# A change to a kernel

A Trainium2 kernel in raw Bass. Each change is traced through the code before it is run; then its result is given, and at the end why.

## The inputs

The reference program's inputs, by name, type and shape:

~~~text
x: float32 [8, 512, 512]
ctx_768: float32 [8, 512, 384]
L0_xattn_Wv: float32 [256, 512]
L0_xattn_bv: float32 [256]
L0_xattn_Wt: float32 [256, 384]
L0_xattn_bt: float32 [256]
L0_ffn_w1: float32 [2048, 512]
L0_ffn_conv_w: float32 [2048, 1, 3]
L0_ffn_conv_b: float32 [2048]
L0_ffn_w2: float32 [512, 2048]
L1_xattn_w_q: float32 [512, 512]
L1_xattn_b_q: float32 [512]
L1_xattn_w_k: float32 [384, 512]
L1_xattn_b_k: float32 [512]
L1_xattn_w_v: float32 [384, 512]
L1_xattn_b_v: float32 [512]
L1_xattn_w_o: float32 [512, 512]
L1_xattn_b_o: float32 [512]
L1_ffn_W_r: float32 [512, 512]
L1_ffn_W_k: float32 [512, 512]
L1_ffn_W_v: float32 [512, 512]
L1_ffn_mu_r: float32 [512]
L1_ffn_mu_k: float32 [512]
~~~

## The kernel

This version passes the check below. Parts that the changes do not touch are left out, as marked.

~~~python
from contextlib import ExitStack
import numpy as np
import concourse.bass as bass
from concourse import mybir
F32 = mybir.dt.float32
F16 = mybir.dt.float16
BF16 = mybir.dt.bfloat16
ALU = mybir.AluOpType
ACT = mybir.ActivationFunctionType
AX = mybir.AxisListType
P = 128
B, S, D = 8, 512, 512
DC, H0, F = 384, 256, 2048
NH, DH = 16, 32
TT = S // P
KD, KC, KH, KF = D // P, DC // P, H0 // P, F // P
NG = 4
EPS_LN = 1e-5
EPS_DEN = 1e-8
ROUND = 1.5 * 2.0 ** 23
WS = 64.0
MROW = 3 * DH
MS = 64.0
class Tally:
    def __init__(self, sem, per, by=1, credited=None):
# ... lines 26 to 36 stand in the diff
            wq_d, bq_d, wk_d, bk_d, wvv_d, bvv_d, wo_d, bo_d, wr_d, wkk_d, wvo_d, mur_d, muk_d, out_d):
    with ExitStack() as ctx:
        X = ctx.enter_context(nc.sbuf_tensor("X", [P, B * TT * D], F32))
        ident = ctx.enter_context(nc.sbuf_tensor("ident", [P, P], F32))
        ones = ctx.enter_context(nc.sbuf_tensor("ones", [P, P], F32))
        mhalf = ctx.enter_context(nc.sbuf_tensor("mhalf", [P, TT], F32))
        banks = [ctx.enter_context(nc.psum_tensor(f"bank{i}", [P, 512], F32)) for i in range(8)]
        def tile(b, q):
            return X[:, bass.ds(b * (TT * D) + q * D, D)]
        wsum = ctx.enter_context(nc.sbuf_tensor("wsum", [P, 2 * B], F32))
        env = dict(nc=nc, wsum=wsum, X=X, ident=ident, ones=ones, mhalf=mhalf, banks=banks, tile=tile)
        with ExitStack() as ffn:
            raw = [ffn.enter_context(nc.sbuf_tensor(n, [P, KD * F], F32)) for n in ("w1raw", "w2raw")]
            cosine_attention(env, x_d, ctx_d, wv_d, bv_d, wt_d, bt_d, raw, w1_d, w2_d)
            ternary_ffn(env, raw, w1_d, cw_d, cb_d, w2_d)
        softmax_attention(env, ctx_d, wq_d, bq_d, wk_d, bk_d, wvv_d, bvv_d, wo_d, bo_d)
        channel_mix(env, wr_d, wkk_d, wvo_d, mur_d, muk_d, out_d)
# ... lines 54 to 59 left out
def norm_tools(env, a, sem, tally, load=None, parts=False):
    nc, X, tile = env["nc"], env["X"], env["tile"]
    st, mv, ve, rstd, z = a["st"], a["mv"], a["ve"], a["rstd"], a["z"]
    s_st, s_mv, s_ve, s_rstd, s_z, s_T = (tally(n, per) for n, per in
                                          (("st", TT), ("mv", TT), ("ve", 1), ("rstd", 1), ("z", TT), ("T", KD)))
    def stats(e, b, q):
        if load is not None and q == 0:
            load.wait(e, b, 1)
        e.bn_stats(st[:, q, :], tile(b, q)).then_inc(s_st.sem, 1)
# ... lines 69 to 72 left out
    def normalise(e, b):
        s_rstd.wait(e, b, 1)
        s_T.wait(e, b, 0)
        for q in range(TT):
            e.tensor_scalar(z[:, q, :], tile(b, q), mv[:, q, 0:1], rstd[:, q:q + 1],
                            ALU.subtract, ALU.mult).then_inc(s_z.sem, 1)
# ... lines 79 to 83 left out
    def pool(e, b):
        s_mv.wait(e, b, TT)
        s_z.wait(e, b, 0)
        e.tensor_scalar(ve[:, :], mv[:, :, 1], EPS_LN, None, ALU.add).then_inc(s_ve.sem, 1)
        s_ve.wait(e, b, 1)
        e.tensor_tensor(rstd[:, :], ve[:, :], env["mhalf"][:, :], ALU.pow).then_inc(s_rstd.sem, 1)
    def chunk(e, b, c, bank, src=None):
        for q in range(TT):
            last = e.transpose(bank[:, q * P:(q + 1) * P], (src or z)[:, q, c * P:(c + 1) * P], env["ident"][:, :])
        last.then_inc(s_T.sem, 1)
    def tensor(e, b, T, free, ready=None, src=None):
        (ready or s_z).wait(e, b, TT)
# ... lines 96 to 101 left out
def load_split(items, s_raw, s_hi, s_lo):
# ... lines 103 to 105 left out
    def scalar(e, which=range(len(items))):
        for n in which:
            src, stage, hi, lo = items[n]
            e.wait_ge(s_raw[n], 16)
            e.activation(hi, stage, ACT.Copy, scale=WS).then_inc(s_hi, 1)
    def vector(e, which=range(len(items))):
        for n in which:
            src, stage, hi, lo = items[n]
            e.wait_ge(s_hi, n + 1)
            e.scalar_tensor_tensor(lo, stage, WS, hi, ALU.mult, ALU.subtract).then_inc(s_lo, 1)
# ... lines 116 to 119 left out
def cosine_attention(env, x_d, ctx_d, wv_d, bv_d, wt_d, bt_d, raw, w1_d, w2_d):
    nc, X, tile, banks, ident, ones = (env[k] for k in ("nc", "X", "tile", "banks", "ident", "ones"))
    with ExitStack() as ctx:
        sb = lambda n, shape, dt=F32: ctx.enter_context(nc.sbuf_tensor("a_" + n, shape, dt))
        sem = lambda n: ctx.enter_context(nc.semaphore("a_" + n))
        a = dict(st=sb("st", [P, TT, 6]), mv=sb("mv", [P, TT, 2]), ve=sb("ve", [P, TT]), rstd=sb("rstd", [P, TT]),
                 z=sb("z", [P, TT, D]))
        zh, zl = sb("zh", [P, KD, S], F16), sb("zl", [P, KD, S], F16)
        cf, ch, cl = sb("cf", [P, KC, S]), sb("ch", [P, KC, S], F16), sb("cl", [P, KC, S], F16)
# ... lines 129 to 138 left out
        tally = lambda n, per, by=1: Tally(sem(n), per, by, credited)
# ... lines 140 to 142 left out
        s_zh, s_zl = tally("zh", KD), tally("zl", KD)
        s_ch, s_cl = tally("ch", 1), tally("cl", 1)
# ... lines 145 to 149 left out
        stats, moments, normalise, ln_p, chunk, ln_t, s_T, s_z, s_rstd = norm_tools(env, a, sem, tally, s_x, parts=True)
# ... lines 151 to 158 left out
        def _(e):
# ... lines 160 to 165 left out
            def body(b):
# ... lines 167 to 169 left out
                s_cl.wait(e, b, 0)
# ... lines 171 to 174 left out
        def _(e):
            e.memset(ident[:, :], 0.0).then_inc(s_const, 1)
            e.memset(ones[:, :], 1.0).then_inc(s_const, 1)
# ... lines 178 to 181 left out
            def context(b):
                s_ch.wait(e, b, 1)
                e.tensor_tensor(cl[:, :, :], cf[:, :, :], ch[:, :, :], ALU.subtract).then_inc(s_cl.sem, 1)
# ... lines 185 to 189 left out
            def add(b):
# ... lines 191 to 204 left out
        def _(e):
# ... lines 206 to 219 left out
            def context(b):
                s_cf.wait(e, b, 1)
                s_proj.wait(e, b, KH - 2 * KH)
                e.activation(ch[:, :, :], cf[:, :, :], ACT.Copy).then_inc(s_ch.sem, 1)
# ... lines 224 to 252 left out
        def _(e):
            def low(b, c):
                s_zh.wait(e, b, c + 1)
                e.tensor_tensor(zl[:, c, :], T[c % 2][:, :], zh[:, c, :], ALU.subtract).then_inc(s_zl.sem, 1)
# ... lines 257 to 268 left out
            def reciprocals(b):
                s_w.wait(e, b, 0)
                s_root.wait(e, b, 1)
                e.reciprocal(rt[:, :], nt[:, :]).then_inc(s_rec.sem, 1)
                s_root.wait(e, b, 2)
                e.reciprocal(rv[:, :], nv[:, :]).then_inc(s_rec.sem, 1)
                s_rec.wait(e, b, 2)
# ... lines 276 to 319 left out
        def _(e):
            e.wait_ge(s_const, 4)
            def project(b):
                s_y.wait(e, b, 0)
                for i, m in enumerate(order):
# ... lines 325 to 330 left out
                    k, wh, wl, ih, il = (KD, wvh, wvl, zh, zl) if v else (KC, wth, wtl, ch, cl)
                    for c in range(k):
                        cols = slice(c * H0 + (m % KH) * P, c * H0 + (m % KH + 1) * P)
# ... lines 334 to 350 left out
            def dots(b, q):
                s_pl.wait(e, b, 2 * KH)
                s_y.wait(e, b, 0)
                for m in range(KH):
                    rows = slice(q * P, (q + 1) * P)
# ... lines 356 to 379 left out
def ternary_ffn(env, raw, w1_d, cw_d, cb_d, w2_d):
    nc, X, tile, banks, ident, ones = (env[k] for k in ("nc", "X", "tile", "banks", "ident", "ones"))
    with ExitStack() as ctx:
        sb = lambda n, shape, dt=F32: ctx.enter_context(nc.sbuf_tensor("f_" + n, shape, dt))
        sem = lambda n: ctx.enter_context(nc.semaphore("f_" + n))
        credited = []
        tally = lambda n, per, by=1: Tally(sem(n), per, by, credited)
# ... lines 387 to 389 left out
        zh, zl = sb("zh", [P, KD, S], F16), sb("zl", [P, KD, S], F16)
# ... lines 391 to 408 left out
        s_wd, s_ws, s_wp, s_wm, s_wt, s_wq, s_c = (sem(n) for n in ("wd", "ws", "wp", "wm", "wt", "wq", "c"))
        s_zh, s_zl = tally("zh", KD), tally("zl", KD)
# ... lines 411 to 421 left out
        s_o, s_res = tally("o", TT), tally("res", TT)
        stats, moments, normalise, ln_p, chunk, ln_t, s_T, s_z, s_rstd = norm_tools(env, a, sem, tally, parts=True)
# ... lines 424 to 463 left out
        def _(e):
# ... lines 465 to 468 left out
            def middle(b, j):
                s_g.wait(e, b, max(j - NY + 1, 0))
                s_h.wait(e, b, j + 1)
                e.activation(y[:, j % NY, :], HB[j % NHB][:, :], ACT.Identity, bias=cb[:, j:j + 1],
                             scale=cwm[:, 3 * j + 1:3 * j + 2]).then_inc(s_y.sem, 1)
            def late(b, j):
                s_c3.wait(e, b, j + 1 - NTP)
                e.activation(t[:, j % NTP, 0:S - 1], HB[j % NHB][:, 1:S], ACT.Copy,
                             scale=cwm[:, 3 * j + 2:3 * j + 3]).then_inc(s_t.sem, 1)
# ... lines 478 to 537 left out
        def _(e):
# ... lines 539 to 569 left out
            def low(b, c):
                s_zh.wait(e, b, c + 1)
                e.tensor_tensor(zl[:, c, :], T[c % 2][:, :], zh[:, c, :], ALU.subtract).then_inc(s_zl.sem, 1)
# ... lines 573 to 598 left out
            def scales(b):
# ... lines 600 to 607 left out
                e.tensor_scalar(s2[:, :], s2[:, :], 127.0, None, ALU.mult).then_inc(s_am2.sem, 1)
# ... lines 609 to 613 left out
            def residual(b, q):
                s_rs2.wait(e, b, 1)
                s_o.wait(e, b, q + 1)
                e.scalar_tensor_tensor(tile(b, q), OB[q % 2][:, :], rs2[:, q:q + 1], tile(b, q),
                                       ALU.mult, ALU.add).then_inc(s_res.sem, 1)
            def back(b):
                s_am2.wait(e, b, 2)
                s_res.wait(e, b, 0)
# ... lines 622 to 673 left out
            for j in range(SHARED, KF):
                e.tensor_tensor(g(j), g(j), s2b[:, :], ALU.mult).then_inc(s_end, 1)
            s_o.wait(e, B - 1, 0)
            for n, j in enumerate(range(SHARED, KF)):
                e.wait_ge(s_end, n + 1)
                e.tensor_scalar(gq[:, j, :], g(j), ROUND, ROUND, ALU.add, ALU.subtract).then_inc(s_ends, 1)
# ... lines 680 to 685 left out
        def _(e):
            def taken(b, n):
                s_c1.wait(e, b, n)
            def linear1(b):
                s_zl.wait(e, b, KD)
                for j in range(KF):
                    taken(b, max(j + 1 - NHB, 0))
                    for c in range(KD):
                        cols = slice(c * F + j * P, c * F + (j + 1) * P)
# ... lines 695 to 697 left out
            def maxima(b):
                s_pk.wait(e, b, s_pk.per)
# ... lines 700 to 703 left out
            def spread(b):
                s_dg.wait(e, b, TT)
                e.matmul(AB[:, :], ones[:, :], diag[:, :, :], start=True, stop=True).then_inc(s_bc.sem, 1)
            def linear2(b, q, tail=False):
# ... lines 708 to 712 left out
                s_res.wait(e, b, max(q - 1, 0))
                for j in range(KF):
                    last = e.matmul(OB[q % 2][:, :], gq[:, j, q * P:(q + 1) * P], w2q[:, j * D:(j + 1) * D],
                                    start=(j == 0), stop=(j == KF - 1))
                last.then_inc(s_o.sem, 1)
            def transposed(b, c):
# ... lines 719 to 721 left out
                else:
                    s_zl.wait(e, b, c - 1)
                chunk(e, b, c, T[c % 2])
            def step(b, first, ahead):
# ... lines 726 to 729 left out
                if not first:
# ... lines 731 to 733 left out
                    transposed(b + 1, 3)
                if not first:
                    linear2(b - 1, 1)
                maxima(b)
                if not first:
                    linear2(b - 1, 2)
                spread(b)
                if not first:
                    linear2(b - 1, 3)
            e.wait_ge(s_ws, 1)
            e.matmul(AB[:, 0:2], ones[:, :], wsum[:, :], start=True, stop=True).then_inc(s_wp, 1)
            ln_t(e, 0, T, s_zl, s_r2)
            e.wait_ge(s_wq, 1)
            steps(step, e)
# ... lines 748 to 758 stand in the diff
        credited = []
        tally = lambda n, per, by=1: Tally(sem(n), per, by, credited)
        z = sb("z", [P, TT, D])
        a = dict(st=sb("st", [P, TT, 6]), mv=sb("mv", [P, TT, 2]), ve=sb("ve", [P, TT]), rstd=sb("rstd", [P, TT]),
                 z=z)
        zh, zl = sb("zh", [P, KD, S], F16), sb("zl", [P, KD, S], F16)
        cf, ch, cl = sb("cf", [P, KC, S]), sb("ch", [P, KC, S], F16), sb("cl", [P, KC, S], F16)
        wh, wl = {}, {}
        for n, k in (("q", KD), ("k", KC), ("v", KC), ("o", KD)):
            wh[n], wl[n] = sb(f"w{n}h", [P, k * D], F16), sb(f"w{n}l", [P, k * D], F16)
        bq, bk, bv, bo = sb("bq", [P, NG]), sb("bk", [P, NG]), sb("bv", [P, NG]), sb("bo", [P, D])
# ... lines 770 to 798 stand in the diff
                                  s_raw, s_hi, s_lo)
        def group(b, m, ahead):
            return (b, m + ahead) if m + ahead < NG else (b + 1, m + ahead - NG)
        def steps(step, e):
            def batch(b, first, last):
                for m in range(NG):
                    step(b, m, first, last)
            batch(0, True, False)
            batches(e, 1, B - 1, lambda b: batch(b, False, False))
            batch(B - 1, False, True)
        def what(b, m, first, last):
            return (None if last and m + 2 >= NG else group(b, m, 2),
                    None if last and m + 1 >= NG else group(b, m, 1),
                    (b, m - 1) if m else None if first else (b - 1, NG - 1))
# ... lines 813 to 815 left out
        def _(e):
            def context(b):
                s_cl.wait(e, b, 0)
                e.dma_start(cf[:, :, :], (ctx_d[bass.ds(b * DC, DC), :]).rearrange("(c p) s -> p c s", p=P))\
                    .then_inc(s_cf.sem, 16)
            def stack(b, m, w):
                if w == 0:
                    s_sc.wait(e, b, 16 * (m + 1) - 16 * NG)
                s_qkh.wait(e, b, 2 * m + w + 1)
                s_qkl.wait(e, b, 2 * m + w + 1)
                dst = (QA, KA)[w]
                parts = ((qkh, qkh, qkl), (qkh, qkl, qkh))[w]
                for i in range(3):
                    for h in range(4):
                        e.dma_start(dst[i * DH:(i + 1) * DH, m, h, :], parts[i][h * DH:(h + 1) * DH, w, :])\
                            .then_inc(s_sh[m].sem, 16)
            def maxima(b, m):
                s_mrow.wait(e, b, m + 1)
                e.dma_start(QA[MROW:MROW + 1, m, :, :], mrow[0:4, :]).then_inc(s_md[m].sem, 16)
            def step(b, m, first, last):
                proj, nxt, div = what(b, m, first, last)
                if m == 0 and not last:
                    context(b + 1)
                if proj:
                    stack(*proj, 0)
                    stack(*proj, 1)
                if nxt:
                    maxima(*nxt)
            for dst, src in ((bq, bq_d), (bk, bk_d), (bv, bv_d), (bo, bo_d)):
                e.dma_start(dst[:, :], src).then_inc(s_b, 16)
            ws(e)
            context(0)
            for m in range(2):
                stack(0, m, 0)
                stack(0, m, 1)
            maxima(0, 0)
            steps(step, e)
        @block.gpsimd
        def _(e):
            ln_p(e, 0)
# ... lines 856 to 870 stand in the diff
                e.tensor_tensor(atl[:, m, :], AT[:, :], ath[:, m, :], ALU.subtract).then_inc(s_al.sem, 1)
# ... lines 872 to 891 stand in the diff
        def _(e):
# ... lines 893 to 899 stand in the diff
                e.activation(ch[:, c, :], cf[:, c, :], ACT.Copy).then_inc(s_ch.sem, 1)
            def queries(b, m, w):
                s_qkl.wait(e, b, 2 * m + w)
                s_p.wait(e, b, 2 * m + w + 1)
                e.activation(qkf[:, :], (R6, R7)[w][:, :], ACT.Identity, bias=(bq, bk)[w][:, m:m + 1],
                             scale=1 / WS).then_inc(s_qkf.sem, 1)
                s_sh[(m - 1) % NG].wait(e, b, 2 * NSH if m else 0)
# ... lines 907 to 926 stand in the diff
                e.activation(ath[:, m, :], AT[:, :], ACT.Copy).then_inc(s_ah.sem, 1)
# ... lines 928 to 951 stand in the diff
            for c in range(KD):
                high(0, c)
# ... lines 954 to 1011 stand in the diff
                stats(e, 0, q)
            moments(e, 0)
            normalise(e, 0)
            wvec(e)
            for c in range(KD):
                low(0, c)
# ... lines 1018 to 1025 stand in the diff
        def _(e):
            reader = {}
# ... lines 1028 to 1142 stand in the diff
        sb = lambda n, shape, dt=F32: ctx.enter_context(nc.sbuf_tensor("m_" + n, shape, dt))
        sem = lambda n: ctx.enter_context(nc.semaphore("m_" + n))
        credited = []
        tally = lambda n, per, by=1: Tally(sem(n), per, by, credited)
        a = dict(st=sb("st", [P, TT, 6]), mv=sb("mv", [P, TT, 2]), ve=sb("ve", [P, TT]), rstd=sb("rstd", [P, TT]),
                 z=sb("z", [P, TT, D]))
        stage = sb("stage", [P, 3, KD * D])
        zf = sb("zf", [P, KD, S + 1])
        mu, omu = sb("mu", [P, 2 * KD]), sb("omu", [P, 2 * KD])
        part, xf = sb("part", [P, 2, S]), sb("xf", [P, 3, S])
        xh, xl = sb("xh", [P, 2 * KD, S], F16), sb("xl", [P, 2 * KD, S], F16)
        kf, kk = sb("kf", [P, 2, S]), sb("kk", [P, 3, S])
        kh, kl = sb("kh", [P, KD, S], F16), sb("kl", [P, KD, S], F16)
        r, y = sb("r", [P, TT, D]), sb("y", [P, 2, D])
        wh = [sb(f"wh{i}", [P, KD * D], F16) for i in range(3)]
        wl = [sb(f"wl{i}", [P, KD * D], F16) for i in range(3)]
        T, KB, RB, VB = banks[0:2], banks[2:4], banks[4:6], banks[6:8]
        s_hi, s_lo, s_mu, s_c = (sem(n) for n in ("hi", "lo", "mu", "c"))
        s_raw = [sem(f"raw{i}") for i in range(3)]
        s_zf = tally("zf", KD)
        s_part, s_xf, s_xh, s_xl = (tally(n, 2 * KD) for n in ("part", "xf", "xh", "xl"))
        s_kp, s_kf, s_kk, s_kh, s_kl = (tally(n, KD) for n in ("kp", "kf", "kk", "kh", "kl"))
        s_rp, s_r, s_vp, s_y, s_x = (tally(n, TT) for n in ("rp", "r", "vp", "y", "x"))
        s_out = tally("out", 1, 16)
        ln_v, ln_p, ln_t, s_T, s_z = norm_tools(env, a, sem, tally)
        ws, wa, wvec = load_split([(d.rearrange("(c p) n -> p c n", p=P), stage[:, i, :], wh[i][:, :], wl[i][:, :])
# ... lines 1169 to 1172 left out
        def _(e):
# ... lines 1174 to 1176 left out
            def store(b):
                s_x.wait(e, b, TT)
                s_out.wait(e, b, 0)
                e.dma_start(out_d[bass.ds(b, 1), :, :].rearrange("o (q p) d -> p (o q) d", p=P),
                            X[:, bass.ds(b * (TT * D), TT * D)].rearrange("p (q d) -> p q d", d=D))\
# ... lines 1182 to 1186 left out
        def _(e):
            e.memset(zf[:, :, 0:1], 0.0).then_inc(s_c, 1)
            e.wait_ge(s_mu, 32)
            e.tensor_scalar(omu[:, :], mu[:, :], -1.0, 1.0, ALU.mult, ALU.add).then_inc(s_c, 1)
            def mixed(b):
                for i in range(2 * KD):
                    s_xh.wait(e, b, i + 1)
                    e.tensor_tensor(xl[:, i, :], xf[:, i % 3, :], xh[:, i, :], ALU.subtract).then_inc(s_xl.sem, 1)
            def squared(b):
                s_vp.wait(e, b, 0)
                for m in range(KD):
                    s_kh.wait(e, b, m + 1)
                    e.tensor_tensor(kl[:, m, :], kk[:, m % 3, :], kh[:, m, :], ALU.subtract).then_inc(s_kl.sem, 1)
# ... lines 1200 to 1211 left out
        def _(e):
            def transposed(b):
                s_xf.wait(e, b, 0)
                for c in range(KD):
                    s_T.wait(e, b, c + 1)
                    e.activation(zf[:, c, 1:S + 1], T[c % 2][:, :], ACT.Copy).then_inc(s_zf.sem, 1)
            def mix(b, i):
# ... lines 1219 to 1224 left out
                if i:
# ... lines 1226 to 1230 left out
                    e.activation(xh[:, i - 1, :], xf[:, (i - 1) % 3, :], ACT.Copy).then_inc(s_xh.sem, 1)
            def keys(b):
                s_vp.wait(e, b, 0)
                for m in range(KD):
                    s_kk.wait(e, b, max(m - 1, 0))
                    s_kp.wait(e, b, m + 1)
                    e.activation(kf[:, m % 2, :], KB[m % 2][:, :], ACT.Relu, scale=1 / WS).then_inc(s_kf.sem, 1)
# ... lines 1238 to 1241 left out
                    e.activation(kh[:, m, :], kk[:, m % 3, :], ACT.Copy).then_inc(s_kh.sem, 1)
            def gate(b, q):
                s_y.wait(e, b, 0)
                s_rp.wait(e, b, q + 1)
                e.activation(r[:, q, :], RB[q % 2][:, :], ACT.Sigmoid, scale=1 / WS).then_inc(s_r.sem, 1)
# ... lines 1247 to 1257 left out
            e.wait_ge(s_c, 2)
# ... lines 1259 to 1267 left out
        def _(e):
            def mix(b, i):
# ... lines 1270 to 1272 left out
                e.scalar_tensor_tensor(xf[:, i % 3, :], zf[:, c, 1:S + 1], mu[:, i:i + 1], part[:, i % 2, :],
                                       ALU.mult, ALU.add).then_inc(s_xf.sem, 1)
            def gated(b, q):
                s_r.wait(e, b, q + 1)
                s_vp.wait(e, b, q + 1)
# ... lines 1278 to 1280 left out
            def add(b, q):
                s_y.wait(e, b, q + 1)
                e.tensor_tensor(tile(b, q), tile(b, q), y[:, q % 2, :], ALU.add).then_inc(s_x.sem, 1)
# ... lines 1284 to 1304 left out
        def _(e):
            def product(bank, wide_h, wide_l, tall_h, tall_l, n):
                for c in range(n):
                    e.matmul(bank, wide_h(c), tall_h(c), start=(c == 0), stop=False)
                    e.matmul(bank, wide_h(c), tall_l(c), start=False, stop=False)
                    last = e.matmul(bank, wide_l(c), tall_h(c), start=False, stop=(c == n - 1))
                return last
            def keys(b):
                for m in range(KD):
# ... lines 1314 to 1316 left out
                    cols = lambda w: lambda c: w[:, c * D + m * P:c * D + (m + 1) * P]
                    product(KB[m % 2][:, :], cols(wh[0]), cols(wl[0]), lambda c: xh[:, c, :], lambda c: xl[:, c, :],
                            KD).then_inc(s_kp.sem, 1)
            def gates(b):
                for q in range(TT):
# ... lines 1322 to 1324 left out
                    rows = lambda x: lambda c: x[:, KD + c, q * P:(q + 1) * P]
                    product(RB[q % 2][:, :], rows(xh), rows(xl), lambda c: wh[1][:, c * D:(c + 1) * D],
                            lambda c: wl[1][:, c * D:(c + 1) * D], KD).then_inc(s_rp.sem, 1)
            def values(b):
                for q in range(TT):
                    if q == 0:
                        s_kl.wait(e, b, KD)
                    s_y.wait(e, b, max(q - 1, 0))
                    rows = lambda x: lambda c: x[:, c, q * P:(q + 1) * P]
                    product(VB[q % 2][:, :], rows(kh), rows(kl), lambda c: wh[2][:, c * D:(c + 1) * D],
                            lambda c: wl[2][:, c * D:(c + 1) * D], KD).then_inc(s_vp.sem, 1)
# ... lines 1336 to 1382 left out
~~~

## The check

Each version is built for the chip and then run in the instruction-level simulator with its race detector on. The run must end, and the outputs must be finite and agree with the reference within bounds. A version can fail by a data race, a semaphore race, a deadlock, NaN or inf, wrong values, a read of memory that it has not written, or a refusal by the build. The simulator fills memory that was never written with NaN and refuses most reads of bytes that still belong to an earlier tile. The race detector takes semaphore waits and drains, with what follows from them, as order. Queue order serves between TensorE's matmuls and transposes, except in the row-tile case below; on another engine it does not order a compute instruction's write after an earlier compute instruction's read, whatever the distance. It also counts as data races, when nothing orders them, two engines on one PSUM bank and 32-partition quadrant, reads included; two matmuls from different row tiles of one tiling mode into one bank and quadrant; and two Pool instructions in which different Q7 cores both read or both write the same 16 partitions, the cores being counted from each operand's start partition. A wait on an engine's compute instruction covers its earlier compute instructions. Most reads of SBUF or PSUM bytes last written under another tensor's name are refused, padding included.

## Change 1, to the kernel above

~~~diff
--- before.py
+++ after.py
@@ -26,11 +26,13 @@
         self.sem, self.per, self.by = sem, per, by
         if credited is not None:
             credited.append(self)
+    def count(self, b, k):
+        return b * (self.per * self.by) + k * self.by + 1
     def wait(self, eng, b, k):
-        n = b * (self.per * self.by) + k * self.by
-        if isinstance(n, int) and n <= 0:
+        n = self.count(b, k)
+        if isinstance(n, int) and n <= 1:
             return
-        eng.wait_ge(self.sem, n + 1)
+        eng.wait_ge(self.sem, n)
         if not isinstance(n, int) and eng.engine in (mybir.EngineType.Pool, mybir.EngineType.DVE, mybir.EngineType.SP):
             eng.nop(nofuse=True)
 def program(nc, x_d, ctx_d, wv_d, bv_d, wt_d, bt_d, w1_d, cw_d, cb_d, w2_d,
@@ -748,11 +750,18 @@
             for q in range(TT):
                 linear2(B - 1, q, True)
 def softmax_attention(env, ctx_d, wq_d, bq_d, wk_d, bk_d, wv_d, bv_d, wo_d, bo_d):
-    nc, X, tile, banks, ident = (env[k] for k in ("nc", "X", "tile", "banks", "ident"))
-    FIRST_MAX = (0, 1, 2, 3, 4, 4, 5, 6, 8, 9, 10, 12, 13, 14, 15, 16, 16)
+    nc, X, tile, banks, ident, ones = (env[k] for k in ("nc", "X", "tile", "banks", "ident", "ones"))
     UNITS = 4 * TT
-    T_UNIT, O_UNIT, A_UNIT = 4, 11, 6
     NSH = 12
+    K_UNIT, V_UNIT, A_UNIT = (1, 4, 1, 1), (4, 8, 4, 4), (10, 15, 10, 10)
+    RC_UNITS, AN_UNIT = (1, 3, 5, 7), 8
+    T_UNIT = 0
+    PV_UNIT, DN_UNIT = (7, 11, 15), 13
+    OUTPUT = {(0, 14): ((0, 0), (0, 1)), (0, 15): ((0, 2), (0, 3)),
+              (1, 4): ((1, 0),), (1, 5): ((1, 1),), (1, 6): ((1, 2),), (1, 7): ((1, 3), (2, 0)),
+              (1, 8): ((2, 1),), (1, 9): ((2, 2),), (1, 10): ((2, 3),),
+              (1, 11): ((3, 0),), (1, 12): ((3, 1),), (1, 13): ((3, 2),), (1, 14): ((3, 3),)}
+    RESIDUAL = {(1, 0): 0, (1, 8): 1, (1, 11): 2, (1, 15): 3}
     with ExitStack() as ctx:
         sb = lambda n, shape, dt=F32: ctx.enter_context(nc.sbuf_tensor("s_" + n, shape, dt))
         sem = lambda n: ctx.enter_context(nc.semaphore("s_" + n))
@@ -770,29 +779,30 @@
         qkf = sb("qkf", [P, S])
         qkh, qkl = sb("qkh", [P, 2, S], F16), sb("qkl", [P, 2, S], F16)
         QA, KA = sb("QA", [P, NG, 4, S], F16), sb("KA", [P, NG, 4, S], F16)
-        V = sb("V", [P, NG, TT, 2, 3 * DH])
+        V = sb("V", [P, NG, TT, 4 * DH])
         mx, mrow = sb("mx", [P, TT, 4]), sb("mrow", [4, S], F16)
-        E = sb("E", [P, 2, TT, S])
-        rden = sb("rden", [P, 2, S])
+        E, total = sb("E", [P, 8, S]), sb("total", [P, 4, S])
+        rden = sb("rden", [P, S])
         AT = sb("AT", [P, S])
         ath, atl = sb("ath", [P, NG, S], F16), sb("atl", [P, NG, S], F16)
-        SC, MX, AV, R6, R7 = banks[0:2], banks[2:4], banks[4:6], banks[6], banks[7]
+        SC, MX, NUM, DEN, R6, R7 = banks[0:2], banks[2:4], banks[4], banks[5], banks[6], banks[7]
         s_hi, s_lo, s_b, s_c = (sem(n) for n in ("hi", "lo", "b", "c"))
         s_raw = [sem(f"raw{i}") for i in range(4)]
         s_cf = tally("cf", 1, 16)
         s_zh, s_zl, s_ch, s_cl = tally("zh", KD), tally("zl", KD), tally("ch", KC), tally("cl", 1)
         s_p, s_qkf, s_qkh, s_qkl = (tally(n, 2 * NG) for n in ("p", "qkf", "qkh", "qkl"))
-        s_vp, s_V = tally("vp", NG), tally("V", 2 * NG)
+        s_vp, s_V = tally("vp", NG), tally("V", NG)
         s_sh = [tally(f"sh{m}", 2 * NSH, 16) for m in range(NG)]
         s_mx, s_red = tally("mx", 16 * NG), tally("red", 16 * NG)
         s_mT, s_mrow = tally("mT", NG), tally("mrow", NG)
         s_md = [tally(f"md{m}", 1, 16) for m in range(NG)]
-        s_sc, s_ex, s_pv = tally("sc", 16 * NG), tally("ex", 16 * NG), tally("pv", 4 * NG)
-        s_rc, s_an = tally("rc", 2 * NG), tally("an", 4 * NG)
+        s_sc, s_ex, s_pv = tally("sc", 16 * NG), tally("ex", 16 * NG), tally("pv", 16 * NG)
+        s_sum, s_dn, s_av = tally("sum", 4 * NG), tally("dn", 8 * NG), tally("av", NG)
+        s_rc, s_an = tally("rc", 4 * NG), tally("an", NG)
         s_ab, s_ah, s_al = (tally(n, NG) for n in ("ab", "ah", "al"))
         s_o, s_res, s_bo = tally("o", TT), tally("res", TT), tally("bo", TT)
         stats, moments, normalise, ln_p, chunk, ln_t, s_T, s_z, s_rstd = norm_tools(env, a, sem, tally, parts=True)
-        qs, es = QA[:, :, :, :].rearrange("p m h s -> p (m h s)").bitcast(F32), E[:, :, :, :].rearrange("p h t s -> p (h t s)")
+        qs, es = QA[:, :, :, :].rearrange("p m h s -> p (m h s)").bitcast(F32), E[:, :, :].rearrange("p u s -> p (u s)")
         ws, wa, wvec = load_split([(d.rearrange("(c p) n -> p c n", p=P), st[:, o:o + k * D], wh[n][:, :], wl[n][:, :])
                                    for n, k, d, st, o in (("q", KD, wq_d, qs, 0), ("k", KC, wk_d, qs, KD * D),
                                                           ("v", KC, wv_d, es, 0), ("o", KD, wo_d, es, KD * D))],
@@ -856,15 +866,18 @@
             s_rstd.wait(e, 0, 1)
             e.memset(KA[MROW:MROW + 1, :, :, :], MS).then_inc(s_c, 1)
             e.wait_ge(s_c, 1)
-            e.memset(V[:, :, :, :, DH:2 * DH], 1.0).then_inc(s_c, 1)
             def context(b):
                 s_ch.wait(e, b, KC)
                 e.tensor_tensor(cl[:, :, :], cf[:, :, :], ch[:, :, :], ALU.subtract).then_inc(s_cl.sem, 1)
-            def low(b, m):
-                for w in range(2):
-                    s_sh[(m - 1) % NG].wait(e, b, 2 * NSH if m else 0)
-                    s_qkh.wait(e, b, 2 * m + w + 1)
-                    e.tensor_tensor(qkl[:, w, :], qkf[:, :], qkh[:, w, :], ALU.subtract).then_inc(s_qkl.sem, 1)
+            def low(b, m, w):
+                s_sh[(m - 1) % NG].wait(e, b, 2 * NSH if m else 0)
+                s_qkh.wait(e, b, 2 * m + w + 1)
+                e.tensor_tensor(qkl[:, w, :], qkf[:, :], qkh[:, w, :], ALU.subtract).then_inc(s_qkl.sem, 1)
+            def summed(b, m, p, i):
+                s_ex.wait(e, b, 16 * m + 8 * p + 4 + 2 * i + 2)
+                s_dn.wait(e, b, 8 * m + 4 * p)
+                e.tensor_tensor(total[:, 2 * i:2 * i + 2, :], E[:, 2 * i:2 * i + 2, :], E[:, 4 + 2 * i:6 + 2 * i, :],
+                                ALU.add).then_inc(s_sum.sem, 1)
             def divided(b, m):
                 s_o.wait(e, b, 0)
                 s_ah.wait(e, b, m + 1)
@@ -872,20 +885,29 @@
             def step(b, m, first, last):
                 proj, nxt, div = what(b, m, first, last)
                 if proj:
-                    low(*proj)
-                if div:
-                    divided(*div)
-                if m == 0 and not last:
-                    ln_p(e, b + 1)
-                if m == 1 and not last:
-                    context(b + 1)
+                    low(*proj, 0)
+                summed(b, m, 0, 0)
+                if proj:
+                    low(*proj, 1)
+                summed(b, m, 0, 1)
                 if m == 3:
                     for q in range(TT):
                         e.tensor_tensor(tile(b, q), tile(b, q), bo[:, :], ALU.add).then_inc(s_bo.sem, 1)
+                if div and m != 1:
+                    divided(*div)
+                summed(b, m, 1, 0)
+                if m == 0 and not last:
+                    ln_p(e, b + 1)
+                summed(b, m, 1, 1)
+                if div and m == 1:
+                    divided(*div)
+                if m == 1 and not last:
+                    context(b + 1)
             context(0)
             e.wait_ge(s_b, 64)
-            low(0, 0)
-            low(0, 1)
+            for m in range(2):
+                low(0, m, 0)
+                low(0, m, 1)
             steps(step, e)
             divided(B - 1, NG - 1)
         @block.scalar
@@ -893,7 +915,7 @@
             def high(b, c):
                 s_p.wait(e, b, 0)
                 s_T.wait(e, b, c + 1)
-                e.activation(zh[:, c, :], banks[6 + c % 2][:, :], ACT.Copy).then_inc(s_zh.sem, 1)
+                e.activation(zh[:, c, :], (R7, R6)[c % 2][:, :], ACT.Copy).then_inc(s_zh.sem, 1)
             def context(b, c):
                 s_cf.wait(e, b, 1)
                 s_vp.wait(e, b, 0)
@@ -907,20 +929,23 @@
                 s_qkf.wait(e, b, 2 * m + w + 1)
                 e.activation(qkh[:, w, :], qkf[:, :], ACT.Copy).then_inc(s_qkh.sem, 1)
             def values(b, m):
-                s_pv.wait(e, b, 4 * (m + 1) - 4 * NG)
+                s_pv.wait(e, b, 16 * (m + 1) - 16 * NG)
                 s_vp.wait(e, b, m + 1)
-                for i in range(2):
-                    e.activation(V[:, m, :, :, 2 * i * DH:(2 * i + 1) * DH],
-                                 R6[:, :].rearrange("p (t i a d) -> p t i a d", t=TT, i=2, a=2)[:, :, i, :, :],
-                                 ACT.Copy, scale=1 / WS).then_inc(s_V.sem, 1)
-            def exponential(b, m, h, t):
-                if t == 0:
-                    s_pv.wait(e, b, 4 * m + h - 1)
-                s_sc.wait(e, b, 16 * m + 4 * h + t + 1)
-                e.activation(E[:, h % 2, t, :], SC[t % 2][:, :], ACT.Exp, scale=1.0 / float(np.sqrt(DH)))\
+                e.activation(V[:, m, :, :], R6[:, :].rearrange("p (t d) -> p t d", t=TT), ACT.Copy, scale=1 / WS)\
+                    .then_inc(s_V.sem, 1)
+            def exponential(b, m, u):
+                k, h = divmod(u, 4)
+                s_pv.wait(e, b, 16 * m + 4 * k - 4)
+                s_sum.wait(e, b, 4 * m + 2 * (k // 2) - 2 + h // 2 + 1)
+                e.wait_ge(s_sc.sem, s_sc.count(b, 16 * m + u + 1))
+                e.activation(E[:, u % 8, :], SC[u % 2][:, :], ACT.Exp, scale=1.0 / float(np.sqrt(DH)))\
                     .then_inc(s_ex.sem, 1)
+            def numerators(b, m):
+                s_al.wait(e, b, m)
+                e.wait_ge(s_pv.sem, s_pv.count(b, 16 * (m + 1)))
+                e.activation(AT[:, :], NUM[:, :], ACT.Copy).then_inc(s_av.sem, 1)
             def divided(b, m):
-                s_an.wait(e, b, 4 * m + 4)
+                e.wait_ge(s_an.sem, s_an.count(b, m + 1))
                 e.activation(AT[:, :], AT[:, :], ACT.Identity, bias=bv[:, m:m + 1]).then_inc(s_ab.sem, 1)
                 s_o.wait(e, b, 0)
                 s_ab.wait(e, b, m + 1)
@@ -928,24 +953,26 @@
             def rows(b, m):
                 s_mT.wait(e, b, m + 1)
                 s_md[(m - 1) % NG].wait(e, b, 1 if m else 0)
-                e.activation(mrow[:, :], R7[0:4, :], ACT.Copy, scale=-1.0 / MS).then_inc(s_mrow.sem, 1)
+                e.activation(mrow[:, :], MX[0][0:4, :], ACT.Copy, scale=-1.0 / MS).then_inc(s_mrow.sem, 1)
             def step(b, m, first, last):
                 proj, nxt, div = what(b, m, first, last)
                 if proj:
                     queries(*proj, 0)
+                if div:
+                    numerators(*div)
                 for u in range(UNITS):
-                    exponential(b, m, *divmod(u, TT))
-                    if u == TT - 1:
-                        if proj:
-                            queries(*proj, 1)
-                            values(*proj)
-                    if u == A_UNIT and div:
+                    exponential(b, m, u)
+                    if proj and u == K_UNIT[m] + KC:
+                        queries(*proj, 1)
+                    if proj and u == V_UNIT[m] + TT:
+                        values(*proj)
+                    if div and u == A_UNIT[m]:
                         divided(*div)
                     if m == 1 and not last:
                         if T_UNIT <= u < T_UNIT + KD:
                             high(b + 1, u - T_UNIT)
-                        elif 0 <= u - T_UNIT - KD < KC:
-                            context(b + 1, u - T_UNIT - KD)
+                        if V_UNIT[m] + TT <= u < V_UNIT[m] + TT + KC:
+                            context(b + 1, u - V_UNIT[m] - TT)
                 if nxt:
                     rows(*nxt)
             wa(e)
@@ -954,58 +981,57 @@
             for c in range(KC):
                 context(0, c)
             e.wait_ge(s_b, 64)
-            e.wait_ge(s_c, 2)
+            e.wait_ge(s_c, 1)
             for m in range(2):
                 queries(0, m, 0)
                 queries(0, m, 1)
                 values(0, m)
             rows(0, 0)
             steps(step, e)
+            numerators(B - 1, NG - 1)
             divided(B - 1, NG - 1)
         @block.vector
         def _(e):
             def low(b, c):
                 s_zh.wait(e, b, c + 1)
-                e.tensor_tensor(zl[:, c, :], banks[6 + c % 2][:, :], zh[:, c, :], ALU.subtract)\
+                e.tensor_tensor(zl[:, c, :], (R7, R6)[c % 2][:, :], zh[:, c, :], ALU.subtract)\
                     .then_inc(s_zl.sem, 1)
             def maximum(b, m, k):
                 h, q = divmod(k, TT)
                 s_mT.wait(e, b, m)
                 s_mx.wait(e, b, 16 * m + k + 1)
                 e.tensor_reduce(mx[:, q, h:h + 1], MX[q % 2][:, :], AX.X, ALU.max).then_inc(s_red.sem, 1)
-            def divide(b, m, pair):
-                s_pv.wait(e, b, 4 * m + pair + 3)
-                e.reciprocal(rden[:, pair, :], AV[pair][:, :]).then_inc(s_rc.sem, 1)
-                if pair == 0:
-                    s_al.wait(e, b, m)
-                s_rc.wait(e, b, 2 * m + pair + 1)
-                for h, num, row in ((pair, 0, DH), (pair + 2, 3 * DH, 2 * DH)):
-                    e.tensor_tensor(AT[h * DH:(h + 1) * DH, :], AV[pair][num:num + DH, :], rden[row:row + DH, pair, :],
-                                    ALU.mult).then_inc(s_an.sem, 1)
+            def reciprocals(b, m, i):
+                s_an.wait(e, b, m)
+                s_dn.wait(e, b, 8 * (m + 1))
+                e.reciprocal(rden[:, i * P:(i + 1) * P], DEN[:, i * P:(i + 1) * P]).then_inc(s_rc.sem, 1)
+            def divide(b, m):
+                s_av.wait(e, b, m + 1)
+                s_rc.wait(e, b, 4 * (m + 1))
+                e.tensor_tensor(AT[:, :], AT[:, :], rden[:, :], ALU.mult).then_inc(s_an.sem, 1)
             def residual(b, q):
                 s_bo.wait(e, b, q + 1)
                 s_o.wait(e, b, q + 1)
-                e.scalar_tensor_tensor(tile(b, q), banks[6 + q % 2][:, :], 1 / WS, tile(b, q), ALU.mult, ALU.add)\
+                e.scalar_tensor_tensor(tile(b, q), (R6, R7)[q != 1][:, :], 1 / WS, tile(b, q), ALU.mult, ALU.add)\
                     .then_inc(s_res.sem, 1)
             def step(b, m, first, last):
                 proj, nxt, div = what(b, m, first, last)
-                if div:
-                    divide(*div, 0)
                 for u in range(UNITS):
+                    if m == 1 and not first and (m, u) in RESIDUAL:
+                        residual(b - 1, RESIDUAL[m, u])
                     if nxt:
-                        for k in range(FIRST_MAX[u], FIRST_MAX[u + 1]):
-                            maximum(*nxt, k)
+                        maximum(*nxt, u)
+                    if div and u in RC_UNITS:
+                        reciprocals(*div, RC_UNITS.index(u))
+                    if div and u == AN_UNIT:
+                        divide(*div)
                     if m == 0 and not last:
-                        if 4 <= u < 4 + TT:
-                            stats(e, b + 1, u - 4)
-                        if u == 4 + TT:
+                        if 9 <= u < 9 + TT:
+                            stats(e, b + 1, u - 9)
+                        if u == 9 + TT:
                             moments(e, b + 1)
                     if m == 1 and not last and T_UNIT <= u < T_UNIT + KD:
                         low(b + 1, u - T_UNIT)
-                    if m == 0 and not first and O_UNIT <= u < O_UNIT + TT:
-                        residual(b - 1, u - O_UNIT)
-                    if u == TT - 1 and div:
-                        divide(*div, 1)
                 if m == 0 and not last:
                     normalise(e, b + 1)
             for q in range(TT):
@@ -1018,8 +1044,9 @@
             for k in range(UNITS):
                 maximum(0, 0, k)
             steps(step, e)
-            divide(B - 1, NG - 1, 0)
-            divide(B - 1, NG - 1, 1)
+            for i in range(4):
+                reciprocals(B - 1, NG - 1, i)
+            divide(B - 1, NG - 1)
             for q in range(TT):
                 residual(B - 1, q)
         @block.tensor
@@ -1028,115 +1055,137 @@
             def take(i):
                 t, b, k = reader[i]
                 t.wait(e, b, k)
-            def product(bank, wide_h, wide_l, tall_h, tall_l, n):
-                for c in range(n):
-                    e.matmul(bank, wide_h(c), tall_h(c), start=(c == 0), stop=False)
-                    e.matmul(bank, wide_h(c), tall_l(c), start=False, stop=False)
-                    last = e.matmul(bank, wide_l(c), tall_h(c), start=False, stop=(c == n - 1))
-                return last
-            def queries(b, m, w):
+            def product(bank, wide_h, wide_l, tall_h, tall_l, c, n):
+                e.matmul(bank, wide_h(c), tall_h(c), start=(c == 0), stop=False)
+                e.matmul(bank, wide_h(c), tall_l(c), start=False, stop=False)
+                return e.matmul(bank, wide_l(c), tall_h(c), start=False, stop=(c == n - 1))
+            def queries(b, m, w, c):
                 n, k, xh, xl = (("q", KD, zh, zl), ("k", KC, ch, cl))[w]
-                if m == 0:
-                    (s_zl, s_cl)[w].wait(e, b, (KD, 1)[w])
-                if 6 + w in reader:
-                    take(6 + w)
+                if c == 0:
+                    if m == 0:
+                        (s_zl, s_cl)[w].wait(e, b, (KD, 1)[w])
+                    if 6 + w in reader:
+                        take(6 + w)
+                    reader[6 + w] = (s_qkf, b, 2 * m + w + 1)
                 cols = lambda x: lambda c: x[n][:, c * D + m * P:c * D + (m + 1) * P]
-                product((R6, R7)[w][:, :], cols(wh), cols(wl), lambda c: xh[:, c, :], lambda c: xl[:, c, :], k)\
-                    .then_inc(s_p.sem, 1)
-                reader[6 + w] = (s_qkf, b, 2 * m + w + 1)
-            def values(b, m):
-                take(6)
-                for t in range(TT):
-                    rows = lambda x: lambda c: x[:, c, t * P:(t + 1) * P]
-                    cols = lambda x: lambda c: x["v"][:, c * D + m * P:c * D + (m + 1) * P]
-                    last = product(R6[:, t * P:(t + 1) * P], rows(ch), rows(cl), cols(wh), cols(wl), KC)
-                last.then_inc(s_vp.sem, 1)
-                reader[6] = (s_V, b, 2 * (m + 1))
-            def maximum(b, m, h, q):
-                if h == 0 and q == 0:
-                    s_sh[m].wait(e, b, 2 * NSH)
-                s_red.wait(e, b, 16 * m + 4 * h + q - 1)
-                e.matmul(MX[q % 2][:, :], QA[0:MROW, m, h, q * P:(q + 1) * P], KA[0:MROW, m, h, :],
+                last = product((R6, R7)[w][:, :], cols(wh), cols(wl), lambda c: xh[:, c, :], lambda c: xl[:, c, :], c, k)
+                if c == k - 1:
+                    last.then_inc(s_p.sem, 1)
+            def values(b, m, t):
+                if t == 0:
+                    take(6)
+                    reader[6] = (s_V, b, m + 1)
+                rows = lambda x: lambda c: x[:, c, t * P:(t + 1) * P]
+                cols = lambda x: lambda c: x["v"][:, c * D + m * P:c * D + (m + 1) * P]
+                for c in range(KC):
+                    last = product(R6[:, t * P:(t + 1) * P], rows(ch), rows(cl), cols(wh), cols(wl), c, KC)
+                if t == TT - 1:
+                    last.then_inc(s_vp.sem, 1)
+            def maximum(b, m, k):
+                h, q = divmod(k, TT)
+                if k == 0:
+                    e.wait_ge(s_sh[m].sem, s_sh[m].count(b, 2 * NSH))
+                    s_mrow.wait(e, b, m)
+                s_red.wait(e, b, 16 * m + k - 1)
+                e.matmul(MX[k % 2][:, :], QA[0:MROW, m, h, q * P:(q + 1) * P], KA[0:MROW, m, h, :],
                          start=True, stop=True).then_inc(s_mx.sem, 1)
             def rows(b, m):
-                take(7)
-                s_red.wait(e, b, 16 * (m + 1))
+                e.wait_ge(s_red.sem, s_red.count(b, 16 * (m + 1)))
                 for q in range(TT):
-                    last = e.transpose(R7[0:4, q * P:(q + 1) * P], mx[:, q, :], ident[:, :])
+                    last = e.transpose(MX[0][0:4, q * P:(q + 1) * P], mx[:, q, :], ident[:, :])
                 last.then_inc(s_mT.sem, 1)
-                reader[7] = (s_mrow, b, m + 1)
-            def score(b, m, h, t):
-                if h == 0 and t == 0:
-                    s_md[m].wait(e, b, 1)
-                s_ex.wait(e, b, 16 * m + 4 * h + t - 1)
-                e.matmul(SC[t % 2][:, :], KA[0:MROW + 1, m, h, t * P:(t + 1) * P], QA[0:MROW + 1, m, h, :],
+            def score(b, m, u):
+                t, h = divmod(u, 4)
+                if u == 0:
+                    e.wait_ge(s_md[m].sem, s_md[m].count(b, 1))
+                s_ex.wait(e, b, 16 * m + u - 1)
+                e.matmul(SC[u % 2][:, :], KA[0:MROW + 1, m, h, t * P:(t + 1) * P], QA[0:MROW + 1, m, h, :],
                          start=True, stop=True).then_inc(s_sc.sem, 1)
-            def attend(b, m, h, t):
-                pair, second = h % 2, h // 2
-                if not second and t == 0:
-                    s_an.wait(e, b, 4 * m + 2 * pair - 2)
-                rows = slice(64 * second, 64 * second + 64)
-                s_ex.wait(e, b, 16 * m + 4 * h + t + 1)
-                last = e.matmul(AV[pair][rows, :], V[:, m, t, pair, DH * second:DH * second + 64],
-                                E[:, h % 2, t, :], start=(t == 0), stop=(t == TT - 1))
-                if t == TT - 1:
-                    last.then_inc(s_pv.sem, 1)
+            def attend(b, m, t):
+                if t == 0:
+                    s_av.wait(e, b, m)
+                e.wait_ge(s_ex.sem, s_ex.count(b, 16 * m + 4 * t + 4))
+                for h in range(4):
+                    e.matmul(NUM[h * DH:(h + 1) * DH, :], V[:, m, t, h * DH:(h + 1) * DH], E[:, t % 2 * 4 + h, :],
+                             start=(t == 0), stop=(t == TT - 1)).then_inc(s_pv.sem, 1)
+            def denominators(b, m, p):
+                if p == 0:
+                    s_rc.wait(e, b, 4 * m)
+                e.wait_ge(s_sum.sem, s_sum.count(b, 4 * m + 2 * p + 2))
+                for h in range(4):
+                    e.matmul(DEN[h * DH:(h + 1) * DH, :], ones[:, 0:DH], total[:, h, :], start=(p == 0), stop=(p == 1))\
+                        .then_inc(s_dn.sem, 1)
             def transposed(b, c):
+                i = 7 - c % 2
                 if c == 0:
                     s_z.wait(e, b, TT)
-                take(6 + c % 2)
-                chunk(e, b, c, banks[6 + c % 2])
-                reader[6 + c % 2] = (s_zl, b, c + 1)
-            def output(b, q):
-                if q == 0:
-                    s_al.wait(e, b, NG)
-                take(6 + q % 2)
+                take(i)
+                chunk(e, b, c, banks[i])
+                reader[i] = (s_zl, b, c + 1)
+            def output(b, q, c):
+                i = 6 + (q != 1)
+                if c == 0:
+                    if q == 0:
+                        s_al.wait(e, b, NG)
+                    take(i)
+                    reader[i] = (s_res, b, q + 1)
                 rows = lambda x: lambda c: x[:, c, q * P:(q + 1) * P]
                 cols = lambda x: lambda c: x["o"][:, c * D:(c + 1) * D]
-                product(banks[6 + q % 2][:, :], rows(ath), rows(atl), cols(wh), cols(wl), NG).then_inc(s_o.sem, 1)
-                reader[6 + q % 2] = (s_res, b, q + 1)
+                last = product(banks[i][:, :], rows(ath), rows(atl), cols(wh), cols(wl), c, NG)
+                if c == NG - 1:
+                    last.then_inc(s_o.sem, 1)
             def step(b, m, first, last):
                 proj, nxt, div = what(b, m, first, last)
                 if m == 0:
-                    reader[6], reader[7] = (s_V, b, 4), (s_mrow, b, 1)
+                    reader[6], reader[7] = (s_V, b, 2), (s_qkf, b, 4)
                 if proj:
-                    queries(*proj, 0)
-                    queries(*proj, 1)
+                    for c in range(KD):
+                        queries(*proj, 0, c)
+                if div:
+                    attend(*div, TT - 1)
+                    denominators(*div, 1)
                 for u in range(UNITS):
-                    h, t = divmod(u, TT)
-                    before = (b, m, h - 1) if h else (*div, 3) if div else None
-                    if u == TT and proj:
-                        values(*proj)
-                    score(b, m, h, t)
-                    found = range(FIRST_MAX[u], FIRST_MAX[u + 1]) if nxt else ()
-                    for k in found[:1]:
-                        maximum(*nxt, *divmod(k, TT))
-                    if before:
-                        attend(*before, t)
-                    for k in found[1:]:
-                        maximum(*nxt, *divmod(k, TT))
+                    score(b, m, u)
+                    if nxt:
+                        maximum(*nxt, u)
                     if m == 1 and not last and T_UNIT <= u < T_UNIT + KD:
                         transposed(b + 1, u - T_UNIT)
-                    if m == 0 and not first and O_UNIT <= u < O_UNIT + TT:
-                        output(b - 1, u - O_UNIT)
+                    if proj and K_UNIT[m] <= u < K_UNIT[m] + KC:
+                        queries(*proj, 1, u - K_UNIT[m])
+                    if not first:
+                        for q, c in OUTPUT.get((m, u), ()):
+                            output(b - 1, q, c)
+                    if proj and V_UNIT[m] <= u < V_UNIT[m] + TT:
+                        values(*proj, u - V_UNIT[m])
+                    if u == DN_UNIT:
+                        denominators(b, m, 0)
+                    if u in PV_UNIT:
+                        attend(b, m, PV_UNIT.index(u))
                 if nxt:
                     rows(*nxt)
-            ln_t(e, 0, (R6, R7), s_zl)
+            for c in range(KD):
+                if c > 1:
+                    s_zl.wait(e, 0, c - 1)
+                if c == 0:
+                    s_z.wait(e, 0, TT)
+                chunk(e, 0, c, (R7, R6)[c % 2])
             e.wait_ge(s_lo, 4)
-            e.wait_ge(s_c, 2)
+            s_zl.wait(e, 0, KD)
             for m in range(2):
-                queries(0, m, 0)
-                queries(0, m, 1)
-                values(0, m)
-            for h in range(4):
-                for q in range(TT):
-                    maximum(0, 0, h, q)
+                for w, k in ((0, KD), (1, KC)):
+                    for c in range(k):
+                        queries(0, m, w, c)
+                for t in range(TT):
+                    values(0, m, t)
+            for k in range(UNITS):
+                maximum(0, 0, k)
             rows(0, 0)
             steps(step, e)
-            for t in range(TT):
-                attend(B - 1, NG - 1, 3, t)
+            attend(B - 1, NG - 1, TT - 1)
+            denominators(B - 1, NG - 1, 1)
             for q in range(TT):
-                output(B - 1, q)
+                for c in range(NG):
+                    output(B - 1, q, c)
 def channel_mix(env, wr_d, wkk_d, wvo_d, mur_d, muk_d, out_d):
     nc, X, tile, banks, ident = (env[k] for k in ("nc", "X", "tile", "banks", "ident"))
     with ExitStack() as ctx:
~~~

### Trace

1. Hunks, in order.
   - Tally: `count` is split out of `wait`; thresholds are meant to stay the same.
   - Constants: `ones` is imported; new unit tables appear, and `T_UNIT` goes 4 to 0.
   - Buffers: V [P,NG,TT,128], E [P,8,S], new `total`, rden [P,S]. Banks 4 and 5 become NUM and DEN. New semaphores are sum, dn, av; pv, rc, an, V get new periods.
   - Pool: the V ones memset goes; `low` is split per w; `summed` is new.
   - Scalar: exponential order becomes u=(t,h); `numerators` is new; row maxima are read from MX[0]; `high` reads (R7,R6).
   - Vector: reciprocals are in four slices; `divide` is one op; residual places move.
   - Tensor: queries, values and output are issued in pieces per unit; NUM/DEN matmuls; transposes at u=0..3.

2. Tally. Before: skip if n<=0, else wait n+1. After: `count` includes the +1 and the skip is `n <= 1`. The thresholds are identical. Direct `e.wait_ge(s.sem, s.count(...))` occurs only on ACT and PE, which never took the nop branch. Closed.

3. Space. V 12288 to 8192 B, `total` +8192, rden 4096 to 2048: +2048 net. Sum per partition:
   - shared: X 65536, ident/ones/mhalf/wsum 1104;
   - z 8192, zh+zl 8192, cf+ch+cl 12288, weights 28672, bo 2048;
   - qkf 2048, qkh+qkl 4096, QA+KA 32768;
   - V 8192, mrow 1024, E 16384, total 8192;
   - rden 2048, AT 2048, ath+atl 8192;
   - small tiles 272.

   Total 211296, against about 208 KiB, the usable size the Trainium skill's SBUF page gives. It fits by about 1,500 B. The staging view `es` needs 4096 floats, and E has 8*512 = 4096.

4. E slots. Could exp overwrite a live slot? `E[:, u % 8, :]` with u=4k+h last held t=k-2. The `s_pv` wait 16m+4k-4 covers attend k-2, since each attend gives 4. The `s_sum` wait 4m+2(k//2)-2+h//2+1 is exactly the sum of that pair and half. For k=2, h=2: 2, that is summed(0,0) and (0,1). `summed` waits ex 16m+8p+4+2i+2; for p=1, i=1 that is 16. `total` is protected by dn 8m+4p. Closed.

5. NUM/DEN. Each matmul writes quadrant h with its own `start`, K=128 throughout, so the zero regions (bank by quadrant, in the PSUM page) do not meet. attend t=0 waits `s_av` m; denominators p=0 waits rc 4m; reciprocals wait dn 8(m+1) and an m; AT is rewritten only after al m. `ones` was written in cosine_attention under the same tensor. Closed.

6. MX[0] rows. `rows` waits red 16(m+1) before transposing into MX[0][0:4]; the next maximum k=0 waits `s_mrow` m after ACT has copied. Bank 2 is ordered.

7. s_c: one memset now increments it, and ACT waits 1. V is now fully written by the ACT copy of 128 columns per t. Nothing unwritten is read.

8. Step (0,0), m=0, proj=(0,2).
   - PE runs queries w=0, then scores.
   - Queries w=1 run at u=1..3; ACT consumes them at u=4.
   - values at u=4..7, ACT at u=8.
   - attend t=0 at u=7 precedes score 8, so exp 8 (pv 4) is fed; attend 1 at u=11 feeds exp 12.
   - Pool's summed(0,1) follows low(proj,1), which needs the ACT conversion at u=4.

   Nothing circles here.

9. Step (0,1), m=1, not last: proj=(0,3). PE first issues `queries(*proj, 0, c)` for c=0..3, whose last matmul gives s_p increment 2*3+0+1 = 7 for batch 0. Queries w=1 are gated by `K_UNIT[m] <= u < K_UNIT[m] + KC`, K_UNIT[1]=4, KC=3: u=4,5,6. The eighth s_p increment therefore comes only at u=6. Before the change both queries were issued at the head of the step, before any transpose.

10. The transposes for batch 1 now run at u=0..3 (`T_UNIT = 0`). Banks: `i = 7 - c % 2`, so c=0 in R7, c=1 in R6, c=2 in R7, c=3 in R6. After c=0, `reader[7] = (s_zl, 1, 1)`. At c=2, `take(7)` waits for s_zl of batch 1 to have one increment, that is, DVE's `low(1, 0)`.

11. Can `low(1,0)` happen by then? It does `s_zh.wait(e, b, c + 1)`, so it needs ACT's `high(1, 0)`. The unchanged first line of `high` is `s_p.wait(e, b, 0)`, with b=1. `s_p` is made by `tally(n, 2 * NG)`, per 8, by 1. The threshold is 1*8+0+1 = 9. The offset of one matches the credited start value, so eight query products of batch 0 must have finished.

12. Count of s_p at that point: the prologue gives (0,0) and (0,1), two each, 4; step (0,0) gives (0,2), two, 6; step (0,1) gives (0,3,w=0), 7. With the credit that is 8, one short of 9. The missing one is `queries(0, 3, 1, 2)` at u=6 on PE, which sits behind transposed c=2 at u=2 in the same PE program.

13. Does PE reach that wait, and is there another way out? u=0: score, maximum, transposed(1,0) after residual-free `take(7)` = (s_qkf,0,6), which ACT did in step (0,0). u=1: score 1, transposed(1,1) with take(6) = (s_qkf,0,7), given by ACT's queries at the step head. u=2: score needs ex 16+1, given by exp u=0, which ACT issues just before `high(1,0)`. Then PE stops on s_zl. ACT stops inside `high(1,0)` on s_p, right after exponential u=0, and issues nothing further. DVE stops in `low(1,0)`. The TensorE page lets PE pull only LDWEIGHTS ahead, with matmuls in program order, so the w=1 queries cannot overtake the stalled transpose. The cycle is PE to DVE to ACT to PE.

14. Could the credit be larger than 1? Its line is left out, but the passing code waits n+1 for n increments and skips n<=0, which is consistent with one. The old order also needed no slack, because all eight products were queued before T_UNIT.

15. Remaining places. OUTPUT with RESIDUAL for b>=1: output(b-1,0) in R7 ends at (0,15), residual 0 at (1,0) before maxima; output 1 uses R6 at (1,4..7) after transposed c=3 has been taken through zl 4. These are ordered, but lie beyond the stall. Pool's `divided` with m=1 is held until after the sums, so it adds no earlier cycle.

16. Forecast: slots, banks and space close. The certain fault is that `high` waits for all eight query products of the batch, while the eighth is now issued on PE behind a transpose that waits on `high`'s result. It is met in the first batch, step m=1, on every schedule. A hang is expected.

Verdict before the run: it deadlocks (chance of passing: 3 in 100).

### Result

The version deadlocked.

~~~text
DeadlockException: Deadlock detected!
simulate(): machine quiescent with 41 timeline(s) still parked — deadlock:
  core 0 I-4364: parked on SemWait { wait: SyncWait { sync_type: semaphore, id: 187, ant_name: Some("s_qkh"), wait_mode: sem_ge_imm, wait_value: Some(9), wait_reg: None }, receive_overhead_ns: 0 }
  core 0 I-4764: parked on SemWait { wait: SyncWait { sync_type: semaphore, id: 204, ant_name: Some("s_ex"), wait_mode: sem_ge_imm, wait_value: Some(23), wait_reg: None }, receive_overhead_ns: 8 }
  core 0 I-5336: parked on SemWait { wait: SyncWait { sync_type: semaphore, id: 185, ant_name: Some("s_p"), wait_mode: sem_ge_imm, wait_value: Some(9), wait_reg: None }, receive_overhead_ns: 4 }
  core 0 I-6725: parked on SemWait { wait: SyncWait { sync_type: semaphore, id: 181, ant_name: Some("s_zh"), wait_mode: sem_ge_imm, wait_value: Some(6), wait_reg: None }, receive_overhead_ns: 7 }
  core 0 I-8261: parked on SemWait { wait: SyncWait { sync_type: semaphore, id: 182, ant_name: Some("s_zl"), wait_mode: sem_ge_imm, wait_value: Some(6), wait_reg: None }, receive_overhead_ns: 29 }
[cut]
~~~

## Trying a fix

Step 12 found it. In the message, cut after five lines, ACT's `s_p` 9 is `high(1, 0)`, DVE's `s_zh` 6 `low(1, 0)`, PE's `s_zl` 6 transpose c=2. A repair must count only `zh`'s readers; the seventh product is the last of them.

~~~diff
--- before.py
+++ after.py
@@ -914,5 +914,5 @@
         def _(e):
             def high(b, c):
-                s_p.wait(e, b, 0)
+                s_p.wait(e, b, -1)
                 s_T.wait(e, b, c + 1)
                 e.activation(zh[:, c, :], (R7, R6)[c % 2][:, :], ACT.Copy).then_inc(s_zh.sem, 1)
~~~

The wait for batch 1 becomes 8, reached by the w=0 product at the step's head, so `high` and `low` free both banks. The eighth product reads `ch` and `cl`, whose rewrite still waits on `s_vp`. Batch 0 still skips. SBUF use is unchanged. The risk is a second fault never reached before: `OUTPUT` and `RESIDUAL` in later batches, or a race in the new NUM and DEN path; their printed waits appear closed. Chance of passing: 83 in 100.

The patched version passed the check.

The run confirms that the seventh product suffices and shows no second fault; the patched version was not run on a chip. The patch cures the cycle and gives up nothing of the change. One word is too strong: "A repair must count only `zh`'s readers". The wait of 8 still counts w=1 products, which read `ch` and `cl`, and issuing the last w=1 product ahead of the transposes would also break the cycle, if ACT's conversion of it, which frees R7 for transpose c=0, moved ahead of `high(1, 0)` as well; that is not tried.

## Why change 1 failed

A wait that guards an overwrite must cover the last reader of that buffer; it may name a later event only if that event does not itself depend on the overwrite. Here it named the last product of the batch, which reads `ch` and `cl`. That was harmless while both products were issued at the head of the step, ahead of the transposes.

A chip would hang too: the TensorE page keeps matmuls in program order, and the waits form the cycle in the code. That is not run.

The trace in hindsight. The forecast before the run was right, and steps 9 to 13 decided it. Recounted, the `s_qkf` readers 6 and 7 in step 13 hold. Step 14 rested on the left-out credit line; the stall shows that no larger credit filled the gap. Step 15's later orderings lay beyond the stall; the patched version runs them and passes.

To carry over. When the issue order on one engine is split into later units, recount each wait that named the old last product against what is issued before it, and ask which product really is the last reader of the buffer being overwritten.
